# A change to a kernel

A Trainium2 kernel in Tile. Each change is traced through the code before it is run; then its result is given, and at the end why.

## The inputs

The reference program's inputs, by name, type and shape:

~~~text
x: float32 [4, 256, 56, 56]
L0_conv_w1: float32 [32, 256]
L0_conv_b1: float32 [32]
L0_conv_w2: float32 [32, 256]
L0_conv_b2: float32 [32]
L0_conv_w3: float32 [256, 256]
L0_conv_b3: float32 [256]
L0_conv_wp: float32 [2, 2]
L0_conv_bp: float32 [2]
L0_conv_bn1_g: float32 [34]
L0_conv_bn1_b: float32 [34]
L0_conv_bn1_m: float32 [34]
L0_conv_bn1_v: float32 [34]
L0_conv_cw1: float32 [32, 34]
L0_conv_bn2_g: float32 [32]
L0_conv_bn2_b: float32 [32]
L0_conv_bn2_m: float32 [32]
L0_conv_bn2_v: float32 [32]
L0_conv_cw2: float32 [32, 32]
L0_conv_cb2: float32 [32]
L1_attn_qkv_w: float32 [768, 256]
L1_attn_qkv_b: float32 [768]
L1_attn_proj_w: float32 [256, 256]
L1_attn_proj_b: float32 [256]
L1_ffn_attention_mask: float32 [8, 1, 1, 4096]
L1_ffn_wr: float32 [256, 1]
L1_ffn_br: float32 [1]
L1_ffn_w1: float32 [256, 1024]
L1_ffn_b1: float32 [1024]
L1_ffn_w2: float32 [1024, 256]
L1_ffn_b2: float32 [256]
~~~

## The kernel

This version passes the check below. Parts that the changes do not touch are left out, as marked.

~~~python
from contextlib import ExitStack
import concourse.bass as bass
import concourse.tile as tile
from concourse import mybir
from concourse._compat import with_exitstack
F32 = mybir.dt.float32
BF16 = mybir.dt.bfloat16
AF = mybir.ActivationFunctionType
ALU = mybir.AluOpType
AX = mybir.AxisListType
PSUM = bass.MemoryType.PSUM
DRAM = bass.MemoryType.DRAM
P = 128
NB = 4
C = 256
H = W = 56
HW = H * W
KS = 7
PAD = 3
KK = KS * KS
WP = W + 2 * PAD
REL = 32
SH = 8
BN_EPS = GN_EPS = 1e-5
LN_EPS = 1e-5
NH = 8
DH = 32
SCALE = DH**-0.5
# ... lines 29 to 31 left out
CH = 8 * W
NCH = HW // CH
NT = (HW + P - 1) // P
# ... lines 35 to 41 left out
COL = {name: i for i, name in enumerate(COLS)}
def view(t, offset, dims):
    return bass.AP(t.tensor, t.offset + offset, [list(t.ap[0])] + [list(d) for d in dims])
# ... lines 45 to 53 left out
ROW, COLUMN = 0, 1
SLOTS = (
# ... lines 56 to 61 left out
RB = 4
# ... lines 63 to 66 left out
def conv_layer(ctx: ExitStack, tc: tile.TileContext, d, xs: bass.AP):
    nc = tc.nc
    x = d["x"]
    const = ctx.enter_context(tc.tile_pool(name="conv_const", bufs=1))
    dram = ctx.enter_context(tc.tile_pool(name="conv_dram", bufs=1, space=DRAM))
# ... lines 72 to 93 left out
    same = const.tile([P, P], F32, name="same")
    nc.scalar.dma_start(same, d["same"])
    eps = const.tile([P, 1], F32, name="eps")
    nc.vector.memset(eps, GN_EPS)
    col = lambda name: par[:, COL[name] : COL[name] + 1]
# ... lines 99 to 105 left out
    prp = ctx.enter_context(tc.tile_pool(name="pre_psum", bufs=1, space=PSUM))
    with tc.tile_pool(name="pos", bufs=1) as pp:
# ... lines 108 to 112 left out
        for i in range(0, PLANE, CH):
# ... lines 114 to 118 left out
            pt = pp.tile([2, CH], F32, tag="pt", name=f"pt{i}", bufs=3)
# ... lines 120 to 124 left out
        for j in range(2):
# ... lines 126 to 129 left out
            for t, (ki, kj, way, taps) in enumerate(SLOTS):
                src = ppd[j, ki : ki + 1, kj : kj + 1]
# ... lines 132 to 141 left out
        nc.scalar.activation(cen, cen, AF.Relu, bias=tp1, scale=sp1)
# ... lines 143 to 148 left out
    sp = ctx.enter_context(tc.tile_pool(name="pre_small", bufs=2))
    stp = ctx.enter_context(tc.tile_pool(name="stag", bufs=1))
    ap = ctx.enter_context(tc.tile_pool(name="a12", bufs=3))
    x3p = ctx.enter_context(tc.tile_pool(name="x3", bufs=2))
# ... lines 153 to 157 left out
    mm = ctx.enter_context(tc.tile_pool(name="mm", bufs=2, space=PSUM))
    accp = ctx.enter_context(tc.tile_pool(name="acc", bufs=2, space=PSUM))
    zp = ctx.enter_context(tc.tile_pool(name="z", bufs=1, space=PSUM))
    ve, te, se, sy = (
        InOrder(tc, e) for e in (nc.vector, nc.tensor, nc.scalar, nc.sync)
    )
    blocks = [(n, b) for n in range(NB) for b in range(H // RB)]
    held = {}
    def statistics(n):
        xv = x[n].rearrange("(c p) f -> p c f", p=P)
        st = sp.tile([P, 2, NCH, 6], F32, tag="st", name=f"st{n}")
# ... lines 169 to 188 left out
        rs = sp.tile([P, 2], F32, tag="rs", name=f"rs{n}")
# ... lines 190 to 194 left out
    def planes(n, q):
        gm, rs = held["norm", n]
        f = slice(q * CH, (q + 1) * CH)
        at = f"{n}_{q}"
# ... lines 199 to 206 left out
        pt = prp.tile([P, 512], F32, tag="pre", name=f"p12_{at}")
# ... lines 208 to 219 left out
        for g in range(2):
            pt = prp.tile([P, 512], F32, tag="pre", name=f"p3_{at}_{g}")
# ... lines 222 to 232 left out
        rows = stag[:, :2].rearrange("p a h w -> p (a h) w")
# ... lines 234 to 237 left out
        for _ in range(3):
# ... lines 239 to 247 left out
        for of, to in places:
# ... lines 249 to 255 left out
    def shifted(n, b, c, w, which):
        for way, t, rows in ((COLUMN, c, RB + 2 * PAD), (ROW, w, RB)):
            for g in range(4):
                off = b * RB * WP + (g * WP if way == ROW else g)
# ... lines 260 to 269 left out
    def load_values(k):
        n, b = blocks[k]
        xc = x3p.tile([P, SH, RB + 2 * PAD, WP], F32, tag="xc", name=f"xc_{k}")
# ... lines 273 to 281 left out
    def load_relation(k):
# ... lines 283 to 287 left out
        src = a1d[n, :, b * FB4 : (b + 1) * FB4]
# ... lines 289 to 293 left out
    def relation(k):
# ... lines 295 to 298 left out
        for i, (a, z) in enumerate(GROUPS):
            m = z - a
            ki, kj, way, taps = SLOTS[a]
            pn = taps * REL
            pos = yp.tile([8, 4, FB4], F32, tag="pos", name=f"pos_{k}_{i}")
            sy.dma_start(pos[:, :m], posd[:, a:z, b * FB4 : (b + 1) * FB4])
            first = patch(ac, aw, a, 0)
# ... lines 306 to 318 left out
            p1 = mm.tile([P, 4, 256], F32, tag="mm", name=f"p1_{k}_{i}")
# ... lines 320 to 328 left out
            p2 = mm.tile([P, 4, 256], F32, tag="mm", name=f"p2_{k}_{i}")
# ... lines 330 to 334 left out
    def softmax(k):
# ... lines 336 to 351 left out
        for a, e in ((0, 7), (7, 10), (10, 13)):
            pn = SLOTS[a][3] * REL
# ... lines 354 to 360 left out
        for t in range(NS):
            pn = SLOTS[t][3] * REL
            te.matmul(
                z[:, 0, :FB4], same[:pn], lg[:pn, t], start=t == 0, stop=t == NS - 1,
                skip_group_check=True,
# ... lines 366 to 372 left out
    def values(k):
        xc, xw, xr = held["x", k]
        lg = held.pop(("lg", k))
        acc = accp.tile([P, 512], F32, tag="acc", name=f"acc_{k}")
        held["acc", k] = acc
        def add(t, pn, pr):
            for j in range(4):
                te.matmul(
                    acc[j * REL : (j + 1) * REL, : 2 * FB4], same[:pn, :REL],
                    pr[:pn, 2 * j : 2 * j + 2], start=t == 0, stop=t == NS - 1,
                    skip_group_check=True,
                )
        last = None
        for t in range(NS):
            pn = SLOTS[t][3] * REL
# ... lines 388 to 395 left out
            if last:
                add(*last)
            last = t, pn, pr
            yield
        add(*last)
    def finish(k):
        n, b = blocks[k]
        f = slice(b * FB4, (b + 1) * FB4)
        _, _, xr = held.pop(("x", k))
        acc, rz = held.pop(("acc", k)), held.pop(("rz", k))
        yield
        o = smp.tile([P, 2, FB4], F32, tag="o", name=f"o_{k}")
        ve.tensor_tensor(
            o, acc[:, : 2 * FB4].rearrange("p (s f) -> p s f", s=2),
            rz.unsqueeze(1).to_broadcast([P, 2, FB4]), ALU.mult,
        )
        nc.gpsimd.tensor_tensor(xr, xr, o, ALU.add)
        for _ in range(3):
            yield
        for j in range(4):
            sy.dma_start(quarters(xs, n, j)[:, :, f], xr[j * REL : (j + 1) * REL])
    def whole(steps):
        for _ in steps:
            pass
    whole(statistics(0))
    for q in range(NCH):
        whole(planes(0, q))
    nk = len(blocks)
    for k in range(-2, nk + 1):
# ... lines 425 to 430 left out
        steps = []
        for at, make in ((k, values), (k + 1, softmax), (k + 2, relation), (k - 1, finish)):
            if 0 <= at < nk:
                steps.append(make(at))
        n, b = divmod(k, H // RB)
        if 0 <= k < nk and n + 1 < NB:
            if b == 0:
                steps.append(statistics(n + 1))
            elif b <= NCH:
                steps.append(planes(n + 1, b - 1))
        while steps:
            steps = [s for s in steps if next(s, held) is not held]
class InOrder:
    def __init__(self, tc, engine):
        self.tc, self.engine = tc, engine
    def __getattr__(self, name):
        of = getattr(self.engine, name)
        return lambda *a, **k: self.tc.keep_in_program_order(of(*a, **k))
def layer_norm(nc, ps, pool, mean_w, eps, src, dst, n, width, at):
    p = ps.tile([P, 2, 512], F32, tag="mm", name=f"ln_p_{at}")
    for c in range(2):
        nc.tensor.matmul(p[:, 0, :n], mean_w, src[:, c], start=c == 0, stop=c == 1)
    xc = pool.tile([P, 2, width], F32, tag="ln_xc", name=f"ln_xc_{at}")
    nc.vector.tensor_tensor(
        xc[:, :, :n], src, p[:, 0:1, :n].to_broadcast([P, 2, n]), ALU.subtract
    )
    nc.scalar.activation(dst, xc[:, :, :n], AF.Square)
    for c in range(2):
        nc.tensor.matmul(p[:, 1, :n], mean_w, dst[:, c], start=c == 0, stop=c == 1)
    rs = pool.tile([P, 1, width], F32, tag="ln_rs", name=f"ln_rs_{at}")
    nc.scalar.activation(rs[:, 0, :n], p[:, 1, :n], AF.Sqrt, bias=eps)
    nc.vector.reciprocal(rs[:, 0, :n], rs[:, 0, :n])
    nc.vector.tensor_tensor(
        dst, xc[:, :, :n], rs[:, :, :n].to_broadcast([P, 2, n]), ALU.mult
    )
NP = DH * (DH - 1) // 2
NF = 512
FB = NF // P
LS = 2 * DH + 1
@with_exitstack
# ... lines 471 to 476 stand in the diff
    kp = ctx.enter_context(tc.tile_pool(name="k", bufs=2))
# ... lines 478 to 492 stand in the diff
    ident = const.tile([P, P], F32, name="aident")
    nc.sync.dma_start(ident, d["ident"])
    pairs = const.tile([P, NF], F32, name="pairs")
    nc.sync.dma_start(pairs, d["pairs"])
    pair_to = const.tile([P, FB + 1, P], F32, name="pair_to")
# ... lines 498 to 504 stand in the diff
    mean_w = const.tile([P, P], F32, name="amean")
    nc.vector.memset(mean_w, 1.0 / C)
    eps = const.tile([P, 1], F32, name="aeps")
    nc.vector.memset(eps, LN_EPS)
    NKV = 4
    vts, lss = [], []
    for i in range(NKV):
        v = const.tile([P, 2, 3, DH], F32, name=f"v{i}")
        nc.gpsimd.memset(v[:, :, 1], 1.0)
        ls = const.tile([P, 4, LS], F32, name=f"ls{i}")
        nc.gpsimd.memset(ls[:, :, 2 * DH :], 1.0)
# ... lines 516 to 733 stand in the diff
    const = ctx.enter_context(tc.tile_pool(name="ffn_const", bufs=1))
    tp = ctx.enter_context(tc.tile_pool(name="ft", bufs=2))
    up = ctx.enter_context(tc.tile_pool(name="u", bufs=2))
    rp = ctx.enter_context(tc.tile_pool(name="rank", bufs=2))
    lnp = ctx.enter_context(tc.tile_pool(name="ffn_ln", bufs=2))
    hp = ctx.enter_context(tc.tile_pool(name="h", bufs=2))
    cp = ctx.enter_context(tc.tile_pool(name="cmp", bufs=4))
    mm = ctx.enter_context(tc.tile_pool(name="ffn_mm", bufs=2, space=PSUM))
    ps1 = ctx.enter_context(tc.tile_pool(name="ffn_ps1", bufs=2, space=PSUM))
    ps2 = ctx.enter_context(tc.tile_pool(name="ffn_ps2", bufs=1, space=PSUM))
    par = const.tile([P, len(COLS)], F32, name="fpar")
    nc.sync.dma_start(par, d["par"])
    col = lambda name: par[:, COL[name] : COL[name] + 1]
    w1 = const.tile([P, 2, FF], F32, name="fw1")
    nc.sync.dma_start(w1, d["ffn_w1"].rearrange("(c p) o -> p c o", p=P))
    w2 = const.tile([P, FF // P, C], F32, name="fw2")
    nc.sync.dma_start(w2, d["ffn_w2"].rearrange("(c p) o -> p c o", p=P))
    ident = const.tile([P, P], F32, name="fident")
    nc.sync.dma_start(ident, d["ident"])
    later = const.tile([P, P], F32, name="later")
    nc.sync.dma_start(later, d["later"])
    mean_w = const.tile([P, P], F32, name="fmean")
    nc.vector.memset(mean_w, 1.0 / C)
    eps = const.tile([P, 1], F32, name="feps")
    nc.vector.memset(eps, LN_EPS)
    ones = const.tile([P, P], BF16, name="ones")
    nc.vector.memset(ones, 1.0)
    wr = const.tile([P, 2, P], F32, name="wr")
    for c in range(2):
        nc.vector.tensor_copy(wr[:, c], col(f"wr_{c}").to_broadcast([P, P]))
    full = HW // P
    for b in range(NB):
        t = tp.tile([P, 2, HW], F32, tag="t", name=f"ft{b}")
        u = up.tile([P, 2, HW], F32, tag="u", name=f"u{b}")
        wrow = rp.tile([P, HW], F32, tag="wrow", name=f"wrow{b}")
        for q in range(NCH):
            f = slice(q * CH, (q + 1) * CH)
            nc.sync.dma_start(t[:, :, f], ts[b, :, f].rearrange("(c p) f -> p c f", p=P))
        for q in range(NCH):
            f = slice(q * CH, (q + 1) * CH)
            at = f"f{b}_{q}"
            layer_norm(nc, mm, lnp, mean_w, eps, t[:, :, f], u[:, :, f], CH, CH, at)
# ... lines 776 to 778 left out
            nc.scalar.activation(wrow[:, f], p[:, :CH], AF.Identity, bias=col("br"))
            nc.gpsimd.tensor_tensor(t[:, :, f], t[:, :, f], u[:, :, f], ALU.add)
        wcol = rp.tile([P, NT], F32, tag="wcol", name=f"wcol{b}")
        for m in range(0, full, 8):
            e = min(full, m + 8)
            diag = rp.tile([P, 8, P], F32, tag="diag", name=f"diag{b}_{m}", bufs=1)
            nc.vector.tensor_tensor(
                diag[:, : e - m], wrow[:, m * P : e * P].rearrange("p (t f) -> p t f", f=P),
                ident.unsqueeze(1).to_broadcast([P, e - m, P]), ALU.mult,
            )
            nc.vector.tensor_reduce(wcol[:, m:e], diag[:, : e - m], AX.X, ALU.add)
        if full < NT:
            n = HW - full * P
            last = rp.tile([P, 8, P], F32, tag="diag", name=f"last{b}", bufs=1)
            nc.vector.tensor_tensor(
                last[:n, 0, :n], wrow[:n, full * P :], ident[:n, :n], ALU.mult
            )
            nc.vector.tensor_reduce(wcol[:n, full:], last[:n, 0, :n], AX.X, ALU.add)
        for q in range(NCH):
            f0, f1 = q * CH, (q + 1) * CH
            at = f"{b}_{q}"
            pr = ps1.tile([P, 512], F32, tag="ps1", name=f"pr_{at}")
            for m in range(NT):
                m0 = m * P
                mn = min(P, HW - m0)
                before = cp.tile([P, CH], BF16, tag="cmp", name=f"cmp_{at}_{m}")
                wj = wcol[:mn, m : m + 1]
                a, z = min(max(m0, f0), f1), min(max(m0 + mn, f0), f1)
                if f0 < a:
                    nc.vector.tensor_scalar(
                        before[:mn, : a - f0], wrow[:mn, f0:a], wj, None, ALU.is_lt
                    )
                if z < f1:
                    nc.vector.tensor_scalar(
                        before[:mn, z - f0 :], wrow[:mn, z:f1], wj, None, ALU.is_le
                    )
                if a < z:
                    eq = cp.tile([P, P], BF16, tag="eq", name=f"eq_{at}_{m}")
                    nc.vector.scalar_tensor_tensor(
                        eq[:mn, : z - a], wrow[:mn, a:z], wj, later[:mn, a - m0 : z - m0],
                        ALU.is_le, ALU.mult,
                    )
                    nc.vector.scalar_tensor_tensor(
                        before[:mn, a - f0 : z - f0], wrow[:mn, a:z], wj, eq[:mn, : z - a],
                        ALU.is_lt, ALU.max,
                    )
                nc.tensor.matmul(
                    pr[:, :CH], ones[:mn], before[:mn], start=m == 0, stop=m == NT - 1
                )
            mw = cp.tile([P, CH], F32, tag="mw", name=f"mw_{at}", bufs=2)
            nc.vector.scalar_tensor_tensor(
                mw, pr[:, :CH], float(TOPK), wrow[:, f0:f1], ALU.is_lt, ALU.mult
            )
            h = hp.tile([P, FF // P, CH], F32, tag="h", name=f"h_{at}")
            for k in range(0, FF // P, 2):
                p = mm.tile([P, 2, 512], F32, tag="mm", name=f"ph_{at}_{k}")
                for i in range(2):
# ... lines 836 to 840 left out
                    nc.scalar.activation(
                        h[:, k + i], p[:, i, :CH], AF.Gelu_apprx_tanh, bias=col(f"fb1_{k + i}")
# ... lines 843 to 845 left out
            for c in range(2):
# ... lines 847 to 849 left out
                        start=k == 0, stop=k == FF // P - 1,
                    )
                nc.vector.scalar_tensor_tensor(
                    y[:, c], p[:, c, :CH], col(f"fb2_{c}"), mw, ALU.add, ALU.mult
                )
            nc.vector.tensor_tensor(y, y, t[:, :, f0:f1], ALU.add)
            nc.sync.dma_start(out[b, :, f0:f1].rearrange("(c p) f -> p c f", p=P), y)
def tile_hybrid(tc: tile.TileContext, d, out: bass.AP):
    with tc.tile_pool(name="scratch", bufs=1, space=DRAM) as dram:
        xs = dram.tile([NB, C, HW], F32, name="xs")
        ts = dram.tile([NB, C, HW], F32, name="ts")
        conv_layer(tc, d, xs)
        attn_layer(tc, d, xs, ts)
        ffn_layer(tc, d, ts, out)
def pair_constants():
    import numpy as np
    i, j = np.triu_indices(DH, 1)
    n = np.arange(NP)
    eye = np.eye(DH, dtype=np.float32)
    pairs = np.zeros((DH, NF), np.float32)
    pairs[i, n] = pairs[j, n] = 1
    to_sq = np.zeros((NF, DH), np.float32)
    to_sq[n, i] = to_sq[n, j] = -0.5
    pair_to = np.zeros((FB + 1, P, P), np.float32)
    pair_to[:FB] = np.tile(to_sq.reshape(FB, P, DH), (1, 1, 4))
    pair_to[FB] = 0.5 * np.eye(P, dtype=np.float32)
    rest_to = np.zeros((LS, NF + 2 * P), np.float32)
    rest_to[:DH, :NF] = -0.5 * pairs
    rest_to[2 * DH, NP] = CSHIFT * CSHIFT
    rest_to[:DH, NF : NF + P] = np.tile(0.5 + DH / 2 * eye, (1, 4))
# ... lines 880 to 886 stand in the diff
        "pair_to": pair_to.transpose(1, 0, 2),
        "rest_to": rest_to,
        "unit": unit,
        "own": own,
    }
def layouts(inputs):
    import numpy as np
    f = lambda k: np.asarray(inputs[k])
    c = lambda k: f(f"L0_conv_{k}")
    rep = lambda a: np.tile(a, NB)
    cols = {}
    for k in "gbmv":
        cols[f"bn1_{k}"] = rep(c(f"bn1_{k}")[:REL])
        cols[f"bn2_{k}"] = rep(c(f"bn2_{k}"))
    cols["b1"], cols["b2"], cols["cb2"] = rep(c("b1")), rep(c("b2")), rep(c("cb2"))
    def halves(name, a, n=2):
        for i in range(n):
            cols[f"{name}_{i}"] = a[i * P : (i + 1) * P]
    halves("b3", c("b3").reshape(REL, SH).T.reshape(-1))
    halves("q", f("L1_attn_qkv_b")[:C])
    halves("k", f("L1_attn_qkv_b")[C : 2 * C])
    halves("pb", f("L1_attn_proj_b"))
    halves("fb1", f("L1_ffn_b1"), 8)
    halves("fb2", f("L1_ffn_b2"))
    cols["br"] = np.tile(f("L1_ffn_br"), P)
    halves("wr", f("L1_ffn_wr")[:, 0])
    def diag(w):
        out = np.zeros((P, P), np.float32)
        for n in range(NB):
            out[n * REL : (n + 1) * REL, n * REL : (n + 1) * REL] = w.T
        return out
    def reflected(n):
        lin = np.linspace(-1.0, 1.0, n, dtype=np.float32)
        return np.pad(lin, PAD, mode="reflect")
    g = np.arange(P) // (C // 32)
    cw1 = c("cw1")
    return {
        "x": f("x").reshape(NB, C, HW),
        "par": np.stack([cols[k] for k in COLS], axis=1),
        "par_pos": np.repeat(
            np.stack([c(f"bn1_{k}")[REL:] for k in "gbmv"], axis=1), 4 * NS, axis=0
        ),
        "ident": np.eye(P, dtype=np.float32),
        "turn": np.stack([np.roll(np.eye(P, dtype=np.float32), r, axis=0) for r in (64, 32)], 1),
        "same": np.tile(np.eye(REL, dtype=np.float32), (4, 4)),
        "gavg": (g[:, None] == g[None, :]).astype(np.float32) / np.float32(C // 32),
        "later": (np.arange(P)[None, :] > np.arange(P)[:, None]).astype(np.float32),
        "loc": np.stack(
            [
                np.broadcast_to(reflected(W)[None, :], (WP, WP)),
                np.broadcast_to(reflected(H)[:, None], (WP, WP)),
            ]
        ).reshape(2, WP * WP),
        "wpT": c("wp").T,
        "bp": c("bp")[:, None],
        "w12T": np.concatenate([c("w1"), c("w2")]).T,
        "w3T": c("w3").reshape(REL, SH, C).transpose(1, 0, 2).reshape(C, C).T,
        "cw1_diag": diag(cw1[:, :REL]),
        "cw1_pos": np.einsum("gh,oj->gjho", np.eye(4), cw1[:, REL:]).reshape(8, P)
        .astype(np.float32),
        "cw2_diag": diag(c("cw2")),
# ... lines 948 to 954 stand in the diff
def kernel(**inputs):
    import numpy as np
    import concourse.bacc as bacc
    from concourse.bass_utils import run_bass_kernel_spmd
    nc = bacc.Bacc("TRN2", target_bir_lowering=False, num_devices=1)
    arrays, d = {}, {}
    for name, a in layouts(inputs).items():
        a = np.ascontiguousarray(a)
        arrays[f"in_{name}"] = a
        d[name] = nc.dram_tensor(
            f"in_{name}", a.shape, mybir.dt.from_np(a.dtype), kind="ExternalInput"
        ).ap()
    out = nc.dram_tensor("out", (NB, C, HW), F32, kind="ExternalOutput").ap()
    with tile.TileContext(nc) as tc:
        tile_hybrid(tc, d, out)
    r = run_bass_kernel_spmd(nc, [arrays], core_ids=[0])
    return r.results[0]["out"].reshape(NB, C, H, W)
~~~

## The check

Each version is built for the chip and then run in the instruction-level simulator with its race detector on. The run must end, and the outputs must be finite and agree with the reference within bounds. A version can fail by a data race, a semaphore race, a deadlock, NaN or inf, wrong values, a read of memory that it has not written, or a refusal by the build. The simulator fills memory that was never written with NaN and refuses most reads of bytes that still belong to an earlier tile. Tile gives a tile its slot at its first write; tiles of one tag take their slots in the order in which the code first writes them, while other ready work may be reordered; a deadlock over slots is found when the kernel is built. The race detector takes semaphore waits and drains, with what follows from them, as order. Queue order serves between TensorE's matmuls and transposes, except in the row-tile case below; on another engine it does not order a compute instruction's write after an earlier compute instruction's read, whatever the distance. It also counts as data races, when nothing orders them, two engines on one PSUM bank and 32-partition quadrant, reads included; two matmuls from different row tiles of one tiling mode into one bank and quadrant; and two Pool instructions in which different Q7 cores both read or both write the same 16 partitions, the cores being counted from each operand's start partition. A wait on an engine's compute instruction covers its earlier compute instructions. Most reads of SBUF or PSUM bytes last written under another tensor's name are refused, padding included.

## Change 1, to the kernel above

~~~diff
--- before.py
+++ after.py
@@ -471,6 +471,7 @@
 def attn_layer(ctx: ExitStack, tc: tile.TileContext, d, xs: bass.AP, ts: bass.AP):
     nc = tc.nc
     const = ctx.enter_context(tc.tile_pool(name="attn_const", bufs=1))
+    dram = ctx.enter_context(tc.tile_pool(name="attn_dram", bufs=3, space=DRAM))
     tp = ctx.enter_context(tc.tile_pool(name="t", bufs=3))
     xnp = ctx.enter_context(tc.tile_pool(name="xn", bufs=2))
     lnp = ctx.enter_context(tc.tile_pool(name="attn_ln", bufs=2))
@@ -478,15 +479,20 @@
     php = ctx.enter_context(tc.tile_pool(name="phi", bufs=4))
     cp = ctx.enter_context(tc.tile_pool(name="coef", bufs=2))
     stp = ctx.enter_context(tc.tile_pool(name="sums", bufs=1))
+    qp = ctx.enter_context(tc.tile_pool(name="q", bufs=2))
     outp = ctx.enter_context(tc.tile_pool(name="attn_out", bufs=2))
     mm = ctx.enter_context(tc.tile_pool(name="attn_mm", bufs=2, space=PSUM))
-    accp = ctx.enter_context(tc.tile_pool(name="attn_acc", bufs=2, space=PSUM))
+    accp = ctx.enter_context(tc.tile_pool(name="attn_acc", bufs=1, space=PSUM))
+    sm = ctx.enter_context(tc.tile_pool(name="attn_sm", bufs=1, space=PSUM))
+    ve, te, se, sy = (
+        InOrder(tc, e) for e in (nc.vector, nc.tensor, nc.scalar, nc.sync)
+    )
     par = const.tile([P, len(COLS)], F32, name="apar")
     nc.sync.dma_start(par, d["par"])
     col = lambda name: par[:, COL[name] : COL[name] + 1]
     wqkv = const.tile([P, 2, 3 * C], F32, name="wqkv")
     nc.sync.dma_start(wqkv, d["qkv_wT"].rearrange("(c p) o -> p c o", p=P))
-    wo = const.tile([P, 2, C], F32, name="wo")
+    wo = const.tile([P, 4, C], F32, name="wo")
     nc.sync.dma_start(wo, d["proj_wT"].rearrange("(c p) o -> p c o", p=P))
     kvb = const.tile([P, 2, C], F32, name="kvb")
     nc.sync.dma_start(kvb, d["kv_b"].unsqueeze(0).to_broadcast([P, 2, C]))
@@ -498,7 +504,7 @@
     nc.sync.dma_start(pair_to, d["pair_to"])
     rest_to = const.tile([LS, NF + 2 * P], F32, name="rest_to")
     nc.sync.dma_start(rest_to, d["rest_to"])
-    own = const.tile([P, 4, DH], F32, name="own")
+    own = const.tile([P, 4, 2, DH], F32, name="own")
     nc.sync.dma_start(own, d["own"])
     unit = const.tile([P, 2], F32, name="unit")
     nc.sync.dma_start(unit, d["unit"])
@@ -516,218 +522,328 @@
         vts.append(v)
         lss.append(ls)
     QB = 512
-    nkv = 0
-    for b in range(NB):
-        xn = xnp.tile([P, 2, HW], F32, tag="xn", name=f"xn_{b}")
-        for q in range(0, HW, QB):
+    TILES = [(k, i) for k in range(FB) for i in range(2)]
+    xns, held = {}, {}
+    def load(b, q, tag):
+        t = tp.tile([P, 2, CH], F32, tag=tag, name=f"{tag}{b}_{q}")
+        sy.dma_start(
+            t, xs[b, :, q * CH : (q + 1) * CH].rearrange("(c p) f -> p c f", p=P)
+        )
+        return t
+    def inverse(tile_, rows, n, at):
+        m = len(rows) * n
+        pn = P if m % P == 0 else 112
+        w = m // pn
+        r = lnp.tile([P, w], F32, tag=f"inv{w}", name=f"inv_{at}")
+        for i, row in enumerate(rows):
+            part = pn // len(rows)
+            sy.dma_start(r[i * part : (i + 1) * part], view(row, 0, [[w, part], [1, w]]))
+        for _ in range(4):
+            yield
+        ve.reciprocal(r[:pn], r[:pn])
+        flat = dram.tile([len(rows), n], F32, tag=f"flat{w}", name=f"flat_{at}")
+        sy.dma_start(flat.rearrange("r (a w) -> (r a) w", w=w), r[:pn])
+        for i in range(len(rows)):
+            part = P // len(rows)
+            sy.dma_start(
+                tile_[i * part : (i + 1) * part], flat[i : i + 1].to_broadcast([part, n])
+            )
+        for _ in range(5):
+            yield
+    def normalise(b, q):
+        t = load(b, q, "t")
+        for _ in range(3):
+            yield
+        p = sm.tile([P, 512], F32, tag="sm", name=f"mean_{b}_{q}")
+        for c in range(2):
+            te.matmul(p[:, :CH], mean_w, t[:, c], start=c == 0, stop=c == 1)
+        yield
+        xc = lnp.tile([P, 2, CH], F32, tag="xc", name=f"xc_{b}_{q}")
+        ve.tensor_tensor(xc, t, p[:, :CH].unsqueeze(1).to_broadcast([P, 2, CH]), ALU.subtract)
+        sq = lnp.tile([P, 2, CH], F32, tag="sq", name=f"sq_{b}_{q}", bufs=1)
+        se.activation(sq, xc, AF.Square)
+        yield
+        yield
+        p = sm.tile([P, 512], F32, tag="sm", name=f"var_{b}_{q}")
+        for c in range(2):
+            te.matmul(p[:DH, :CH], mean_w[:, :DH], sq[:, c], start=c == 0, stop=c == 1)
+        yield
+        dev = lnp.tile([1, CH], F32, tag="dev", name=f"dev_{b}_{q}")
+        se.activation(dev, p[:1, :CH], AF.Sqrt, bias=eps[:1])
+        yield
+        rs = lnp.tile([P, CH], F32, tag="rs", name=f"rs_{b}_{q}")
+        yield from inverse(rs, [dev], CH, f"ln{b}_{q}")
+        ve.tensor_tensor(
+            xns[b][:, :, q * CH : (q + 1) * CH], xc,
+            rs.unsqueeze(1).to_broadcast([P, 2, CH]), ALU.mult,
+        )
+    def keys(b, g):
+        xn = xns[b]
+        accs = accp.tile([P, 2, 512], F32, tag="acc", name=f"accs_{b}_{g}")
+        accq = accp.tile([P, 2, 256], F32, tag="accq", name=f"accq_{b}_{g}")
+        held["sums", b, g] = accs, accq
+        kts = {}
+        def channels(q):
             n = min(QB, HW - q)
-            t = tp.tile([P, 2, QB], F32, tag="t", name=f"t{b}_{q}")
-            nc.sync.dma_start(
-                t[:, :, :n], xs[b, :, q : q + n].rearrange("(c p) f -> p c f", p=P)
-            )
-            layer_norm(
-                nc, mm, lnp, mean_w, eps, t[:, :, :n], xn[:, :, q : q + n], n, QB, f"{b}_{q}"
-            )
-        coef, coefd = [], []
+            p = sm.tile([P, 512], F32, tag="sm", name=f"pk_{b}_{g}_{q}")
+            for c in range(2):
+                te.matmul(
+                    p[:, :n], wqkv[:, c, C + g * P : C + (g + 1) * P], xn[:, c, q : q + n],
+                    start=c == 0, stop=c == 1,
+                )
+            kts[q] = kp.tile([P, QB], F32, tag="kT", name=f"kT_{b}_{g}_{q}")
+            ve.tensor_scalar(kts[q][:, :n], p[:, :n], col(f"k_{g}"), None, ALU.add)
+        def tokens(m):
+            m0 = m * P
+            mn = min(P, HW - m0)
+            v, ls = vts[m % NKV], lss[m % NKV]
+            p = sm.tile([P, 512], F32, tag="sm", name=f"pv_{b}_{g}_{m}")
+            for c in range(2):
+                te.matmul(
+                    p[:mn, : 2 * P], xn[:, c, m0 : m0 + mn],
+                    wqkv[:, c, C:].rearrange("p (i o) -> p i o", i=2)[:, :, g * P : (g + 1) * P],
+                    start=c == 0, stop=c == 1,
+                )
+            ve.tensor_tensor(
+                ls[:mn, :, DH : 2 * DH],
+                p[:mn, :P].rearrange("p (h e) -> p h e", e=DH),
+                kvb[:mn, 0, g * P : (g + 1) * P].rearrange("p (h e) -> p h e", e=DH),
+                ALU.add,
+            )
+            ve.tensor_tensor(
+                v[:mn, :, 0::2],
+                p[:mn, P : 2 * P].rearrange("p (h i e) -> p h i e", i=2, e=DH),
+                kvb[:mn, 1, g * P : (g + 1) * P].rearrange("p (h i e) -> p h i e", i=2, e=DH),
+                ALU.add,
+            )
+            nc.gpsimd.tensor_tensor(
+                ls[:mn, :, :DH], ls[:mn, :, DH : 2 * DH], ls[:mn, :, DH : 2 * DH], ALU.mult
+            )
+        def features(m, i):
+            m0 = m * P
+            mn = min(P, HW - m0)
+            q = m0 // QB * QB
+            p = mm.tile([P, 2, 512], F32, tag="mm", name=f"pf{i}_{b}_{g}_{m}")
+            for j in range(2):
+                r = slice((2 * i + j) * DH, (2 * i + j + 1) * DH)
+                te.matmul(
+                    p[:mn, j, :NP], kts[q][r, m0 - q : m0 - q + mn], pairs[r, :NP],
+                    start=True, stop=True,
+                )
+            phi = php.tile([P, 2, 512], F32, tag="phi", name=f"phi{i}_{b}_{g}_{m}")
+            se.activation(phi[:mn, :, :NP], p[:mn, :, :NP], AF.Square)
+            return phi
+        def add(m, i, phi):
+            mn = min(P, HW - m * P)
+            v, ls = vts[m % NKV], lss[m % NKV]
+            first, last = m == 0, m == NT - 1
+            vj = [v[:mn, i, j : j + 2].rearrange("p i e -> p (i e)") for j in range(2)]
+            half = [slice(j * 2 * DH, (j + 1) * 2 * DH) for j in range(2)]
+            for j in range(2):
+                te.matmul(accs[half[j], i, :NP], vj[j], phi[:mn, j, :NP], start=first, stop=last)
+            for j in range(2):
+                te.matmul(
+                    accq[half[j], i, :LS], vj[j], ls[:mn, 2 * i + j], start=first, stop=last
+                )
+        channels(0)
+        tokens(0)
+        yield
+        tokens(1)
+        waiting = []
+        for m in range(NT):
+            for i in range(2):
+                waiting.append((m, i, features(m, i)))
+                if i == 0 and m + 2 < NT:
+                    tokens(m + 2)
+                if i == 1 and m % 4 == 2 and (m + 2) * P < HW:
+                    channels((m + 2) * P)
+                if len(waiting) > 2:
+                    add(*waiting.pop(0))
+                yield
+        for w in waiting:
+            add(*w)
+    def coefficients(b, g):
+        at = f"{b}_{g}"
+        accs, accq = held.pop(("sums", b, g))
+        st = stp.tile([P, 2, NF + P], F32, tag="st", name=f"st_{at}")
+        for i in range(2):
+            ve.tensor_copy(st[:, i, :NP], accs[:, i, :NP])
+        ve.tensor_copy(st[:, :, NF : NF + LS], accq[:, :, :LS])
+        yield
+        yield
+        sums = stp.tile([P, FB + 1, 4, 2, DH], F32, tag="sums", name=f"sums_{at}")
+        def spread(k0, k1, kn, p):
+            for k in range(k0, k1):
+                for i in range(2):
+                    te.transpose(
+                        p[:kn, (k - k0) * 256 + i * P : (k - k0) * 256 + (i + 1) * P],
+                        st[:, i, k * P : k * P + kn], ident,
+                    )
+            for j in range(2):
+                for w in range(2):
+                    s = view(p, j * 64 + (w ^ j) * DH, [[256, k1 - k0], [P, 2], [1, DH]])
+                    ve.tensor_copy(sums[:kn, k0:k1, j::2, w], s[:kn])
+        for k0, k1, kn in ((0, 2, P), (2, 3, P), (3, 4, NP - 3 * P), (4, 5, LS)):
+            spread(k0, k1, kn, sm.tile([P, 512], F32, tag="sm", name=f"pt{k0}_{at}"))
+            yield
+        sf = sums.rearrange("p k h w e -> p k (h w e)")
+        cf = cp.tile([P, FB, 4, 2, DH], F32, tag="cf", name=f"cf_{at}")
+        cff = cf.rearrange("p k h w e -> p k (h w e)")
+        kns = (P, P, P, NP - 3 * P)
+        for k in range(0, FB, 2):
+            p = sm.tile([P, 2, 256], F32, tag="sm", name=f"pc{k}_{at}")
+            for i in range(2):
+                kn = kns[k + i]
+                te.matmul(p[:, i], pair_to[:kn, FB], sf[:kn, k + i], start=True, stop=False)
+                te.matmul(
+                    p[:, i], rest_to[:, (k + i) * P : (k + i + 1) * P], sf[:LS, FB],
+                    start=False, stop=True,
+                )
+            ve.tensor_copy(cff[:, k : k + 2], p)
+            yield
+        p = sm.tile([P, 2, 256], F32, tag="sm", name=f"pd_{at}")
+        for k in range(FB):
+            te.matmul(p[:, 0], pair_to[: kns[k], k], sf[: kns[k], k], start=k == 0, stop=False)
+        te.matmul(p[:, 0], rest_to[:, NF : NF + P], sf[:LS, FB], start=False, stop=True)
+        te.matmul(p[:, 1], rest_to[:, NF + P :], sf[:LS, FB], start=True, stop=True)
+        cd = cp.tile([P, 2, 4, 2, DH], F32, tag="cd", name=f"cd_{at}")
+        ve.tensor_tensor(
+            cd.rearrange("p i h w e -> p i (h w e)"), p,
+            own.rearrange("p h w e -> p (h w e)").unsqueeze(1).to_broadcast([P, 2, 256]),
+            ALU.mult,
+        )
+        held["coef", b, g] = cf, cd
+        yield
+    def project(b, q):
+        f = slice(q * CH, (q + 1) * CH)
+        qT = qp.tile([P, 2, CH], F32, tag="qT", name=f"qT_{b}_{q}")
+        q2 = qp.tile([P, 2, CH], F32, tag="q2", name=f"q2_{b}_{q}")
+        held["q", b, q] = qT, q2
         for g in range(2):
-            accs = accp.tile([P, 2, 512], F32, tag="acc", name=f"accs_{b}_{g}")
-            accq = accp.tile([P, 2, 512], F32, tag="acc", name=f"accq_{b}_{g}")
-            for q in range(0, HW, QB):
-                n = min(QB, HW - q)
-                at = f"{b}_{g}_{q}"
-                p = mm.tile([P, 2, 512], F32, tag="mm", name=f"pk_{at}")
-                for c in range(2):
-                    nc.tensor.matmul(
-                        p[:, 0, :n], wqkv[:, c, C + g * P : C + (g + 1) * P], xn[:, c, q : q + n],
-                        start=c == 0, stop=c == 1,
+            p = sm.tile([P, 512], F32, tag="sm", name=f"pq{g}_{b}_{q}")
+            for c in range(2):
+                te.matmul(
+                    p[:, :CH], wqkv[:, c, g * P : (g + 1) * P], xns[b][:, c, f],
+                    start=c == 0, stop=c == 1,
+                )
+            ve.tensor_scalar(qT[:, g], p[:, :CH], col(f"q_{g}"), SCALE, ALU.add, ALU.mult)
+            nc.gpsimd.tensor_tensor(q2[:, g], qT[:, g], qT[:, g], ALU.mult)
+            yield
+    def queries(b):
+        waiting = []
+        def add(b, q, g, k, i, phi):
+            cf, cd = held["coef", b, g]
+            if (k, i) == TILES[0]:
+                held["acc"] = accp.tile([P, 2, 512], F32, tag="acc", name=f"acc_{b}_{q}_{g}")
+            acc = held["acc"]
+            for j in range(2):
+                te.matmul(
+                    acc[j * 2 * DH : (j + 1) * 2 * DH, i, :CH],
+                    cf[:, k, 2 * i + j].rearrange("p w e -> p (w e)"), phi[:, j, :CH],
+                    start=k == 0, stop=False, skip_group_check=True,
+                )
+            if k < FB - 1:
+                return
+            r = slice(2 * i * DH, 2 * (i + 1) * DH)
+            for s, src in enumerate(held["q", b, q][::-1]):
+                te.matmul(
+                    acc[:, i, :CH],
+                    cd[r, s, 2 * i : 2 * i + 2].rearrange("p h w e -> p (h w e)"), src[r, g],
+                    start=False, stop=s == 1, skip_group_check=True,
+                )
+            if i == 0:
+                held["av", b, q, g] = outp.tile(
+                    [P, 2, CH], F32, tag="av", name=f"av_{b}_{q}_{g}", bufs=3
+                )
+            av = held["av", b, q, g]
+            ve.tensor_copy(av[:, i], acc[:, i, :CH])
+            if i == 1:
+                later.append(divide(b, q, g))
+        for q in range(NCH):
+            for g in range(2):
+                for k, i in TILES:
+                    p = mm.tile([P, 2, 512], F32, tag="mm", name=f"pg{k}{i}_{b}_{q}_{g}")
+                    qT = held["q", b, q][0]
+                    for j in range(2):
+                        r = slice((2 * i + j) * DH, (2 * i + j + 1) * DH)
+                        te.matmul(
+                            p[:, j, :CH], pairs[r, k * P : (k + 1) * P], qT[r, g],
+                            start=True, stop=True,
+                        )
+                    phi = php.tile([P, 2, 512], F32, tag="phi", name=f"ph{k}{i}_{b}_{q}_{g}")
+                    se.activation(
+                        phi[:, :, :CH], p[:, :, :CH], AF.Square,
+                        bias=unit[:, int(k == FB - 1) : int(k == FB - 1) + 1],
                     )
-                kT = kp.tile([P, QB], F32, tag="kT", name=f"kT_{at}")
-                nc.vector.tensor_scalar(kT[:, :n], p[:, 0, :n], col(f"k_{g}"), None, ALU.add)
-                for m0 in range(q, q + n, P):
-                    mn = min(P, HW - m0)
-                    at = f"{b}_{g}_{m0}"
-                    first, last = m0 == 0, m0 + P >= HW
-                    v, ls = vts[nkv % NKV], lss[nkv % NKV]
-                    nkv += 1
-                    p = mm.tile([P, 2, 512], F32, tag="mm", name=f"pv_{at}")
-                    for c in range(2):
-                        nc.tensor.matmul(
-                            p[:mn, 0, : 2 * P], xn[:, c, m0 : m0 + mn],
-                            wqkv[:, c, C:].rearrange("p (i o) -> p i o", i=2)[
-                                :, :, g * P : (g + 1) * P
-                            ],
-                            start=c == 0, stop=c == 1,
-                        )
-                    nc.vector.tensor_tensor(
-                        ls[:mn, :, DH : 2 * DH],
-                        p[:mn, 0, :P].rearrange("p (h e) -> p h e", e=DH),
-                        kvb[:mn, 0, g * P : (g + 1) * P].rearrange("p (h e) -> p h e", e=DH),
-                        ALU.add,
+                    waiting.append((b, q, g, k, i, phi))
+                    if len(waiting) > 2:
+                        add(*waiting.pop(0))
+                    yield
+                    if g == 0 and (k, i) == (0, 0) and q + 1 < NCH:
+                        later.append(project(b, q + 1))
+                    if g == 0 and (k, i) == (1, 1) and b + 1 < NB:
+                        later.append(normalise(b + 1, q))
+        for w in waiting:
+            add(*w)
+    def divide(b, q, g):
+        av = held.pop(("av", b, q, g))
+        rec = outp.tile([P, 2, CH], F32, tag="rec", name=f"rec_{b}_{q}_{g}")
+        yield from inverse(
+            rec.rearrange("p i f -> p (i f)"),
+            [av[(2 * j + 1) * DH : (2 * j + 1) * DH + 1].rearrange("p i f -> p (i f)")
+             for j in range(2)],
+            2 * CH, f"{b}_{q}_{g}",
+        )
+        ve.tensor_tensor(av, av, rec, ALU.mult)
+        if g == 0:
+            held["o", b, q] = av
+            return
+        yield
+        both = held.pop(("o", b, q)), av
+        t = load(b, q, "tr")
+        y = outp.tile([P, 2, CH], F32, tag="y", name=f"y_{b}_{q}")
+        for c in range(2):
+            p = sm.tile([P, 512], F32, tag="sm", name=f"po{c}_{b}_{q}")
+            for g in range(2):
+                for i in range(2):
+                    te.matmul(
+                        p[:, :CH], wo[:, 2 * g + i, c * P : (c + 1) * P], both[g][:, i],
+                        start=g + i == 0, stop=g + i == 2,
                     )
-                    nc.vector.tensor_tensor(
-                        v[:mn, :, 0::2],
-                        p[:mn, 0, P : 2 * P].rearrange("p (h i e) -> p h i e", i=2, e=DH),
-                        kvb[:mn, 1, g * P : (g + 1) * P].rearrange(
-                            "p (h i e) -> p h i e", i=2, e=DH
-                        ),
-                        ALU.add,
-                    )
-                    nc.gpsimd.tensor_tensor(
-                        ls[:mn, :, :DH], ls[:mn, :, DH : 2 * DH], ls[:mn, :, DH : 2 * DH],
-                        ALU.mult,
-                    )
-                    for i in range(2):
-                        p = mm.tile([P, 2, 512], F32, tag="mm", name=f"pf{i}_{at}")
-                        for j in range(2):
-                            r = slice((2 * i + j) * DH, (2 * i + j + 1) * DH)
-                            nc.tensor.matmul(
-                                p[:mn, j, :NP], kT[r, m0 - q : m0 - q + mn], pairs[r, :NP],
-                                start=True, stop=True,
-                            )
-                        phi = php.tile([P, 2, 512], F32, tag="phi", name=f"phi{i}_{at}")
-                        nc.scalar.activation(phi[:mn, :, :NP], p[:mn, :, :NP], AF.Square)
-                        for j in range(2):
-                            o = slice(j * 2 * DH, (j + 1) * 2 * DH)
-                            vj = v[:mn, i, j : j + 2].rearrange("p i e -> p (i e)")
-                            nc.tensor.matmul(
-                                accs[o, i, :NP], vj, phi[:mn, j, :NP], start=first, stop=last
-                            )
-                            nc.tensor.matmul(
-                                accq[o, i, :LS], vj, ls[:mn, 2 * i + j], start=first, stop=last
-                            )
-            at = f"{b}_{g}"
-            st = stp.tile([P, 2, NF + P], F32, tag="st", name=f"st_{at}")
-            nc.vector.tensor_copy(st[:, :, :NP], accs[:, :, :NP])
-            nc.vector.tensor_copy(st[:, :, NF : NF + LS], accq[:, :, :LS])
-            sums = stp.tile([P, FB + 1, 2, 4, DH], F32, tag="sums", name=f"sums_{at}")
-            p0 = mm.tile([P, 2, 512], F32, tag="mm", name=f"pt0_{at}")
-            p1 = mm.tile([P, 2, 512], F32, tag="mm", name=f"pt1_{at}")
-            tr = [p0[:, k // 2, (k % 2) * 256 : (k % 2 + 1) * 256] for k in range(FB)]
-            tr.append(p1[:, 0, :256])
-            for k in range(FB + 1):
-                kn = (P, P, P, NP - 3 * P, LS)[k]
-                for i in range(2):
-                    nc.tensor.transpose(
-                        tr[k][:kn, i * P : (i + 1) * P], st[:, i, k * P : k * P + kn], ident
-                    )
-            for k0, k1, kn, src in ((0, 3, P, p0), (3, 4, NP - 3 * P, p0), (4, 5, LS, p1)):
-                off = 0 if src is p1 else k0 * 256
-                for j in range(2):
-                    for w in range(2):
-                        s = view(
-                            src, off + j * 64 + (w ^ j) * DH, [[256, k1 - k0], [P, 2], [1, DH]]
-                        )[:kn]
-                        nc.vector.tensor_copy(sums[:kn, k0:k1, w, j::2], s)
-            sf = sums.rearrange("p k w h e -> p k (w h e)")
-            pc = mm.tile([P, 2, 512], F32, tag="mm", name=f"pc_{at}")
-            pd = mm.tile([P, 2, 512], F32, tag="mm", name=f"pd_{at}")
-            for k in range(FB):
-                kn = (P, P, P, NP - 3 * P)[k]
-                o = pc[:, k // 2, (k % 2) * 256 : (k % 2 + 1) * 256]
-                nc.tensor.matmul(o, pair_to[:kn, FB], sf[:kn, k], start=True, stop=False)
-                nc.tensor.matmul(
-                    o, rest_to[:, k * P : (k + 1) * P], sf[:LS, FB], start=False, stop=True
-                )
-            for k in range(FB):
-                kn = (P, P, P, NP - 3 * P)[k]
-                nc.tensor.matmul(
-                    pd[:, 0, :256], pair_to[:kn, k], sf[:kn, k], start=k == 0, stop=False
-                )
-            nc.tensor.matmul(
-                pd[:, 0, :256], rest_to[:, NF : NF + P], sf[:LS, FB], start=False, stop=True
-            )
-            nc.tensor.matmul(
-                pd[:, 1, :256], rest_to[:, NF + P :], sf[:LS, FB], start=True, stop=True
-            )
-            cf = cp.tile([P, FB, 2, 4, DH], F32, tag="cf", name=f"cf_{at}")
-            nc.vector.tensor_copy(
-                cf.rearrange("p (i k) w h e -> p i (k w h e)", i=2), pc
-            )
-            cd = cp.tile([P, 2, 2, 4, DH], F32, tag="cd", name=f"cd_{at}")
-            for i in range(2):
-                nc.vector.tensor_tensor(
-                    cd[:, i].rearrange("p w h e -> p w (h e)"),
-                    pd[:, i, :256].rearrange("p (w o) -> p w o", w=2),
-                    own.rearrange("p h e -> p (h e)").unsqueeze(1).to_broadcast([P, 2, P]),
-                    ALU.mult,
-                )
-            coef.append(cf)
-            coefd.append(cd)
-        for q in range(NCH):
-            f = slice(q * CH, (q + 1) * CH)
-            oT = outp.tile([P, 2, CH], F32, tag="oT", name=f"oT_{b}_{q}")
-            t = tp.tile([P, 2, QB], F32, tag="t", name=f"tr{b}_{q}")
-            nc.sync.dma_start(t[:, :, :CH], xs[b, :, f].rearrange("(c p) f -> p c f", p=P))
-            qT = outp.tile([P, 2, CH], F32, tag="qT", name=f"qT_{b}_{q}")
-            q2 = outp.tile([P, 2, CH], F32, tag="q2", name=f"q2_{b}_{q}")
-            p = mm.tile([P, 2, 512], F32, tag="mm", name=f"pq_{b}_{q}")
-            for g in range(2):
-                for c in range(2):
-                    nc.tensor.matmul(
-                        p[:, g, :CH], wqkv[:, c, g * P : (g + 1) * P], xn[:, c, f],
-                        start=c == 0, stop=c == 1,
-                    )
-            for g in range(2):
-                nc.vector.tensor_scalar(
-                    qT[:, g], p[:, g, :CH], col(f"q_{g}"), SCALE, ALU.add, ALU.mult
-                )
-            nc.gpsimd.tensor_tensor(q2, qT, qT, ALU.mult)
-            for g in range(2):
-                at = f"{b}_{q}_{g}"
-                cf, cd = coef[g], coefd[g]
-                acc = accp.tile([P, 2, 512], F32, tag="acc", name=f"acc_{at}")
-                num, den = acc[:, 0, :CH], acc[:, 1, :CH]
-                for i, src in enumerate((q2, qT)):
-                    nc.tensor.matmul(
-                        num, cd[:, i, 0].rearrange("p h e -> p (h e)"), src[:, g],
-                        start=i == 0, stop=False, skip_group_check=True,
-                    )
-                    for h in range(2):
-                        nc.tensor.matmul(
-                            den[(1 - h) * 64 : (2 - h) * 64],
-                            cd[:, i, 1, 2 * h : 2 * h + 2].rearrange("p h e -> p (h e)"),
-                            src[:, g], start=i == 0, stop=False, skip_group_check=True,
-                        )
-                for k in range(FB):
-                    for i in range(2):
-                        p = mm.tile([P, 2, 512], F32, tag="mm", name=f"pg{k}{i}_{at}")
-                        for j in range(2):
-                            r = slice((2 * i + j) * DH, (2 * i + j + 1) * DH)
-                            nc.tensor.matmul(
-                                p[:, j, :CH], pairs[r, k * P : (k + 1) * P], qT[r, g],
-                                start=True, stop=True,
-                            )
-                        phi = php.tile([P, 2, 512], F32, tag="phi", name=f"ph{k}{i}_{at}")
-                        nc.scalar.activation(
-                            phi[:, :, :CH], p[:, :, :CH], AF.Square,
-                            bias=unit[:, int(k == FB - 1) : int(k == FB - 1) + 1],
-                        )
-                        for w in range(2):
-                            for j in range(2):
-                                h = 2 * i + j
-                                o = (h + 2 * w) % 4 * DH
-                                nc.tensor.matmul(
-                                    acc[o : o + DH, w, :CH], cf[:, k, w, h], phi[:, j, :CH],
-                                    start=False, stop=k == FB - 1, skip_group_check=True,
-                                )
-                rec = outp.tile([P, CH], F32, tag="rec", name=f"rec_{at}")
-                nc.vector.reciprocal(rec, den)
-                for i in range(2):
-                    o, r = slice(64 * i, 64 * i + 64), slice(64 - 64 * i, 128 - 64 * i)
-                    nc.vector.tensor_tensor(oT[o, g], num[o], rec[r], ALU.mult)
-            p = mm.tile([P, 2, 512], F32, tag="mm", name=f"po_{b}_{q}")
-            for c in range(2):
-                for g in range(2):
-                    nc.tensor.matmul(
-                        p[:, c, :CH], wo[:, g, c * P : (c + 1) * P], oT[:, g],
-                        start=g == 0, stop=g == 1,
-                    )
-            y = outp.tile([P, 2, CH], F32, tag="y", name=f"y_{b}_{q}")
-            for c in range(2):
-                nc.vector.scalar_tensor_tensor(
-                    y[:, c], p[:, c, :CH], col(f"pb_{c}"), t[:, c, :CH], ALU.add, ALU.add
-                )
-            nc.sync.dma_start(ts[b, :, f].rearrange("(c p) f -> p c f", p=P), y)
+            yield
+            ve.scalar_tensor_tensor(
+                y[:, c], p[:, :CH], col(f"pb_{c}"), t[:, c], ALU.add, ALU.add
+            )
+        yield
+        sy.dma_start(ts[b, :, q * CH : (q + 1) * CH].rearrange("(c p) f -> p c f", p=P), y)
+    later = []
+    def aside():
+        later[:] = [s for s in later if next(s, held) is not held]
+    def run(steps):
+        for _ in steps:
+            aside()
+    for b in range(NB + 1):
+        if b < NB:
+            xns[b] = xnp.tile([P, 2, HW], F32, tag="xn", name=f"xn_{b}")
+        if b == 0:
+            for q in range(NCH):
+                later.append(normalise(0, q))
+                for _ in range(3):
+                    aside()
+            while later:
+                aside()
+            continue
+        run(keys(b - 1, 0))
+        later.append(coefficients(b - 1, 0))
+        aside()
+        run(keys(b - 1, 1))
+        later.append(coefficients(b - 1, 1))
+        later.append(project(b - 1, 0))
+        for _ in range(2):
+            aside()
+        run(queries(b - 1))
+    while later:
+        aside()
 @with_exitstack
 def ffn_layer(ctx: ExitStack, tc: tile.TileContext, d, ts: bass.AP, out: bass.AP):
     nc = tc.nc
@@ -880,7 +996,7 @@
     rest_to[DH : 2 * DH, NF + P :] = np.tile(2 * CSHIFT * eye, (1, 4))
     unit = np.zeros((P, 2), np.float32)
     unit[NP % P, 1] = 1
-    own = np.zeros((P, 4, DH), np.float32)
+    own = np.zeros((P, 4, 2, DH), np.float32)
     own[np.arange(P), np.arange(P) // DH] = 1
     return {
         "pairs": np.tile(pairs, (4, 1)),
@@ -948,7 +1064,9 @@
         "qkv_wT": f("L1_attn_qkv_w").T,
         "kv_b": f("L1_attn_qkv_b")[C:].reshape(2, C),
         **pair_constants(),
-        "proj_wT": f("L1_attn_proj_w").T,
+        "proj_wT": np.pad(
+            f("L1_attn_proj_w").T.reshape(NH, DH, C), ((0, 0), (0, DH), (0, 0))
+        ).reshape(2 * C, C),
         "ffn_w1": f("L1_ffn_w1"),
         "ffn_w2": f("L1_ffn_w2"),
     }
~~~

### Trace

1. The hunks, in order.
 - Pools: `attn_dram` (bufs=3, DRAM) and `q` added; `attn_acc` goes from bufs=2 to 1; `attn_sm` (bufs=1, PSUM) added; InOrder wrappers made.
 - Constants: `wo` becomes [P,4,C] and `own` [P,4,2,DH], with host arrays to match.
 - `load`/`inverse`: DMA a row into a column-like tile, reciprocal, DRAM tile `flat`, broadcast back.
 - `normalise`: mean and variance through tag `sm`, result into `xns[b]`.
 - `keys`: `accs` [P,2,512] tag `acc`; `accq` [P,2,256] tag `accq`; kT, v, ls, phi; adds delayed by two.
 - `coefficients`: st, sums, cf, cd in h,w order, products in `sm`.
 - `project`, `queries`, `divide`: q tiles, `acc`, `av`, `rec`, output to `ts`.
 - Driver: `later`, `aside`, `run`.

2. PSUM space. `attn_mm`: 2 slots × [2,512] fp32 = 4 banks. `acc`: 4 KiB = 2 banks. `accq`: 2·256·4 = 2048 B = 1 bank. `sm`: 1 bank. The sum is 8 of 8, so it fits.

3. Constants. `proj_wT` has 8·64 = 512 rows, and `(c p)` gives c=4. Block 2g+i holds heads 4g+2i and 4g+2i+1, each as 32 weight rows and 32 zero rows. `av` carries numerator at 0..31 and 64..95, denominator at 32..63 and 96..127. The zero rows meet the denominators, so the projection lines up.

4. `inverse` counts. Layer norm: m=448, 448%128=64, so pn=112, w=4, part=112, and 112·4=448. Divide: m=1792, pn=128, w=14, part=64, and 64·14=896. The rows read are partitions 32 and 96, the denominators of j=0 and 1. `rec` rows 0..63 get flat[0] and 64..127 get flat[1], which match the halves. Later dims of `view(row, 0, ...)` stay inside the row's own partition, and the bytes read were all written by `dev` or by both `av` copies.

5. Is `held["coef", b, 1]` ready when queries use it? `coefficients` needs 9 resumptions (2 + 4 + 2 + 1). Two come before `run(queries)`, so it is done at item 6's `aside`. The g=1 adds begin at item 10. `project(b, 0)` finishes both groups in the two asides before. Closed by the counts.

6. Can `av` (bufs=3) deadlock? The fourth tile, (q+1, 1), is first written when item 30 is added, at item 32. It needs av(q,0) released by the projection in `divide(q, 1)`. That generator is appended at item 17 and issues its c=1 matmuls about 12 resumptions later, near item 29. The reader is issued before the writer.

7. `acc` with one slot. The first step of `coefficients(b, 0)` copies `accs` and `accq` in the `aside()` before `run(keys(b, 1))`. For b's g=1 it is copied before `queries` first writes `acc`. Each query `acc` is copied at k=3 for both i before the next tile's first matmul. No cycle.

8. Row tiles. In `features`, K=32 row tile 2i+j writes bank j of `p`; the two matmuls of a tile use different banks, and a slot's next use waits for the Square that read it. In `add` of queries, bank i receives full-height matmuls and then the 64-row tile at 64i only. No two row tiles of one mode meet in a bank.

9. Written bits in query `acc`: `start=k == 0` for j=0 clears quadrants 0–1 of bank i, and for j=1 quadrants 2–3. The i values lie in separate 2 KiB banks. Accumulation is kept.

10. Written bits in `accs`: same layout, 512 fp32 per i, so i=0 and i=1 are separate banks. Sound.

11. Written bits in `accq`. Does its new shape leave each i its own bank? The tile is now `[P, 2, 256]`: i=0 begins at byte 0 and i=1 at byte 1024 of one 2 KiB bank. The removed tile was [P,2,512], with one bank per i. The writes are `accq[half[j], i, :LS], vj[j], ls[...], start=first, stop=last`, with `first = m == 0`. The Trainium skill's PSUM page states that a first matmul clears the bits over the whole bank in the quadrants it writes, and that a later non-first matmul overwrites where the bit is clear.

12. First trips in TensorE order (`waiting` is FIFO):
 - add(0,0): start=True for half 0 and half 1; columns 0..64 hold block 0, bits set.
 - add(0,1): start=True in the same bank and quadrants; all bits are cleared, then columns 256..320 are written and set. Bits of columns 0..64 remain clear.
 - add(1,0): start=False onto columns 0..64 with clear bits: overwrite. Block 0's sums for i=0 are lost.
 - add(1,1): start=False, bits set: accumulates.
 - A middle trip, add(12,0): bits set again since m=1, accumulates. The last, add(24,0), likewise.
 So i=0 ends with tokens 128..3135 only, and i=1 with all 3136.

13. Does another line repair this? No memset or seed of `accq` exists, and the later matmuls of i=0 never carry block 0 again. `coefficients` copies `accq[:, :, :LS]` straight to `st`, then into `sums`, `cf` and `cd`. The loss hits the linear, square and count sums of heads 0, 1, 4 and 5 in every batch, while the pair sums in `accs` still contain all tokens. Since `rest_to` subtracts half the square sums from pair coefficients, the two no longer match. About 4% of these sums is missing, and the ffn's top-k ranking sits downstream. Values remain finite, since the denominators are still dominated by the other blocks.

14. Could the group check refuse it first? These matmuls carry no `skip_group_check`, and the second group opens in a bank where the first has not stopped. How that check treats such columns is not visible in the printed lines, and the Trainium skill does not say. It is the alternative ending, not the main one.

15. Two other shared-bank tiles: in `pc`, p[:,0] is finished with stop before p[:,1] starts, and nothing accumulates into p[:,0] afterwards, its data being kept since only bits clear. `pd` closes column half 0 before starting half 1. Both are sound.

16. Weighing: slots, shapes and order hold as traced. The single certain fault is `accq`: on every schedule, i=1's opening matmul clears i=0's bits. The forecast is finite but wrong attention coefficients, caught by comparison with the reference; a refusal by the group check is the smaller possibility.

Verdict before the run: it gives wrong values (chance of passing: 4 in 100).

### Result

The version deadlocked.

~~~text
DeadlockException: Deadlock detected!
Tile xc_0_2_13502 (needed by I-13503, InstTensorTensor from kernel.py::448) is waiting for a slot of tag 'xc' of pool 'attn_ln' (bufs=2); all of that tag's slots are held by xc_0_0_13471, xc_0_1_13485.
If the tiles on a line above must be live at the same time, raise bufs= for their tag or give some of them another tag.
  line 1086, in kernel: with tile.TileContext(nc) as tc:
~~~

## Trying a fix

The message: `xc_0_2` waits for tag `xc` of `attn_ln` (bufs=2), held by `xc_0_0` and `xc_0_1`. `normalise` writes `xc` at resumption 5 and reads it last at 18. The driver's new `for _ in range(3)` puts the third write at 6 + 5 = 11, and `ve` keeps that write ahead of the freeing multiply. Starts seven apart make it 19, with no extra SBUF; five slots would cost 10752 bytes per partition.

Same slip in `sm`: a yield splits write from read in `normalise` and `divide`. For `po0` of the last query, step 12 of the next `keys` puts `tokens` between them, its `ve` read ahead of the one freeing `sm`. Write and read must share a step.

Steps 11 and 12 hold too: `accq` needs one start per quadrant.

~~~diff
--- before.py
+++ after.py
@@ -558,5 +558,4 @@
         for c in range(2):
             te.matmul(p[:, :CH], mean_w, t[:, c], start=c == 0, stop=c == 1)
-        yield
         xc = lnp.tile([P, 2, CH], F32, tag="xc", name=f"xc_{b}_{q}")
         ve.tensor_tensor(xc, t, p[:, :CH].unsqueeze(1).to_broadcast([P, 2, CH]), ALU.subtract)
@@ -568,5 +567,4 @@
         for c in range(2):
             te.matmul(p[:DH, :CH], mean_w[:, :DH], sq[:, c], start=c == 0, stop=c == 1)
-        yield
         dev = lnp.tile([1, CH], F32, tag="dev", name=f"dev_{b}_{q}")
         se.activation(dev, p[:1, :CH], AF.Sqrt, bias=eps[:1])
@@ -644,5 +642,6 @@
             for j in range(2):
                 te.matmul(
-                    accq[half[j], i, :LS], vj[j], ls[:mn, 2 * i + j], start=first, stop=last
+                    accq[half[j], i, :LS], vj[j], ls[:mn, 2 * i + j],
+                    start=first and i == 0, stop=last, skip_group_check=True,
                 )
         channels(0)
@@ -811,9 +810,8 @@
                         start=g + i == 0, stop=g + i == 2,
                     )
-            yield
             ve.scalar_tensor_tensor(
                 y[:, c], p[:, :CH], col(f"pb_{c}"), t[:, c], ALU.add, ALU.add
             )
-        yield
+            yield
         sy.dma_start(ts[b, :, q * CH : (q + 1) * CH].rearrange("(c p) f -> p c f", p=P), y)
     later = []
@@ -829,5 +827,5 @@
             for q in range(NCH):
                 later.append(normalise(0, q))
-                for _ in range(3):
+                for _ in range(7):
                     aside()
             while later:
~~~

After the patch `xc` lives from resumption 4 to 16 and the third write comes at 18. Every `sm` tile is read in the step that writes it, so the order of the code is itself free of slot cycles. In `accq`, the starts of i=0 clear both halves and i=1 overwrites its clear columns; `skip_group_check` is set on these matmuls, as on those of the query `acc`, without replacing the cure. Remaining risks are a race or value fault in code the build never reached. Chance of passing: 77 in 100.

The patched version passed the check.

The pass confirms that the patch cures the slot cycle; it was not run on a chip. It gives up part of the startup overlap and four waits between an `sm` write and its read. No run tested the `sm` and `accq` hunks alone, so neither is proven. "Write and read must share a step" is too strong: sharing is sufficient, and a yield is harmless where no other `sm` user comes between. It is also harmless where one does come between, if the freeing read does not wait for that user: in the unpatched startup loop the next chunk's mean falls between a variance write and its `dev` read, but that read is on the scalar engine and needs nothing of the mean. So the yields in `normalise` were not shown to make a cycle; the one traced is in `divide`.

## Why change 1 failed

The rule is Tile's slot rule joined to program order: when each tile's last use comes earlier in the code's order than the first write that reuses its slot, that order itself is a valid schedule. A wait for a slot can never end when, for all of that tag's slots, the freeing instruction is kept later on the same engine.

The removed loop called `layer_norm` to completion for each chunk, so every `ln_xc` tile was read for the last time before the next was written. Generators lost that.

On a chip. The build stops while the instructions are being ordered, so no program exists and nothing reaches a chip.

The trace in hindsight. No step ran the startup loop `later.append(normalise(0, q))` with its asides. Step 16's "slots, shapes and order hold as traced" took `xc` as safe, and its "single certain fault" was false for the same reason. Step 6 made this kind of count for `av` only.

Step 2 sized `sm` but never followed its single slot. The second cycle there, between `divide` and a following `tokens`, is derived from the code; no run showed it.

Steps 11 to 13 read `accq` correctly by the PSUM rule for the first matmul, and the patched version lacks that fault: `start=first and i == 0`. The build stopped before it could show, so it was not met first.

To carry over. When generators are interleaved on engines kept in program order, compute for each tag the resumption of its first write and last use, and check that write q+bufs comes after the last use of tile q at the spacing at which the driver starts them, the prologue loop included. Where it comes before, the build deadlocks if program order or data keeps that last use behind the waiting write while all of the tag's other slots stay held, as `ve` did for `xc`.
